# Attention phase: row-max units run up to two head groups ahead, with new group, turn and loop scheduling

A Trainium2 kernel in raw Bass, reviewed for correctness before it was run.

## The reference

~~~python
import numpy as np
import jax
import jax.numpy as jnp
def _softmax(x, axis=-1):
    return jax.nn.softmax(x, axis=axis)
def _gelu(x):
    return jax.nn.gelu(x, approximate=True)
def _silu(x):
    return jax.nn.silu(x)
def _sigmoid(x):
    return jax.nn.sigmoid(x)
def _layernorm(x, axis=-1, eps=1e-05):
    m = jnp.mean(x, axis=axis, keepdims=True)
    v = jnp.var(x, axis=axis, keepdims=True)
    return (x - m) / jnp.sqrt(v + eps)
def _scatter_add(tgt, idx, src, axis=0):
    return tgt.at[idx].add(src)
def _segment_sum(src, seg, n):
    return jax.ops.segment_sum(src, seg, n)
kernel_name = 'mk_recurrent_d1_jaxref_r4_1ab953'
def setup_inputs(seed: int=0):
    np.random.seed(seed)
    _w = jnp.asarray
    def _L0_attn_setup():
        import jax, jax.numpy as jnp
        import numpy as np
        D_MODEL = 256
        NUM_HEADS = 16
        HEAD_DIM = D_MODEL // NUM_HEADS
        SCALE = float(np.sqrt(HEAD_DIM))
        def _xavier(key, shape):
            fan_out, fan_in = shape
            lim = float(np.sqrt(6.0 / (fan_in + fan_out)))
            return jax.random.uniform(key, shape, jnp.float32, -lim, lim)
        key = jax.random.key(seed)
        kx, kqkv, ko = jax.random.split(key, 3)
        B, T = (2, 512)
        x = jax.random.normal(kx, (B, T, D_MODEL), jnp.float32)
        W_qkv = _xavier(kqkv, (3 * D_MODEL, D_MODEL))
        b_qkv = jnp.zeros((3 * D_MODEL,), jnp.float32)
        W_o = _xavier(ko, (D_MODEL, D_MODEL))
        b_o = jnp.zeros((D_MODEL,), jnp.float32)
        return {'x': x, 'W_qkv': W_qkv, 'b_qkv': b_qkv, 'W_o': W_o, 'b_o': b_o}
    _L0_attn_in = _L0_attn_setup()
    def _L0_ffn_setup():
        import jax, jax.numpy as jnp
        import numpy as np
        E = 16
        K = 4
        NG = 4
        TG = 2
        SCALE = 2.5
        NORM_TOPK = True
        H = 256
        I = 128
        SH_I = I * 2
        B, S = (2, 512)
        key = jax.random.key(seed)
        ks = jax.random.split(key, 9)
        def w(k, shape, fan_in):
            return jax.random.normal(k, shape, jnp.float32) * (1.0 / np.sqrt(fan_in))
        return {'hidden_states': jax.random.normal(ks[0], (B, S, H), jnp.float32), 'gate_w': w(ks[1], (E, H), H), 'gate_bias': jnp.zeros((E,), jnp.float32), 'Wg': w(ks[2], (E, I, H), H), 'Wu': w(ks[3], (E, I, H), H), 'Wd': w(ks[4], (E, H, I), I), 'Ws_g': w(ks[5], (SH_I, H), H), 'Ws_u': w(ks[6], (SH_I, H), H), 'Ws_d': w(ks[7], (H, SH_I), SH_I)}
    _L0_ffn_in = _L0_ffn_setup()
    _d = {'L0_attn_x': _L0_attn_in['x'], 'L0_attn_W_qkv': _L0_attn_in['W_qkv'], 'L0_attn_b_qkv': _L0_attn_in['b_qkv'], 'L0_attn_W_o': _L0_attn_in['W_o'], 'L0_attn_b_o': _L0_attn_in['b_o'], 'L0_ffn_gate_w': _L0_ffn_in['gate_w'], 'L0_ffn_gate_bias': _L0_ffn_in['gate_bias'], 'L0_ffn_Wg': _L0_ffn_in['Wg'], 'L0_ffn_Wu': _L0_ffn_in['Wu'], 'L0_ffn_Wd': _L0_ffn_in['Wd'], 'L0_ffn_Ws_g': _L0_ffn_in['Ws_g'], 'L0_ffn_Ws_u': _L0_ffn_in['Ws_u'], 'L0_ffn_Ws_d': _L0_ffn_in['Ws_d']}
    _x0 = _d['L0_attn_x']
    _d['L0_attn_x'] = jax.random.normal(jax.random.fold_in(jax.random.key(seed), 1), (4, 1024, 256), dtype=_x0.dtype)
    del _x0
    return _d
def reference(L0_attn_x, L0_attn_W_qkv, L0_attn_b_qkv, L0_attn_W_o, L0_attn_b_o, L0_ffn_gate_w, L0_ffn_gate_bias, L0_ffn_Wg, L0_ffn_Wu, L0_ffn_Wd, L0_ffn_Ws_g, L0_ffn_Ws_u, L0_ffn_Ws_d):
    def _L0_attn_ref(x, W_qkv, b_qkv, W_o, b_o):
        import jax, jax.numpy as jnp
        import numpy as np
        D_MODEL = 256
        NUM_HEADS = 16
        HEAD_DIM = D_MODEL // NUM_HEADS
        SCALE = float(np.sqrt(HEAD_DIM))
        def _xavier(key, shape):
            fan_out, fan_in = shape
            lim = float(np.sqrt(6.0 / (fan_in + fan_out)))
            return jax.random.uniform(key, shape, jnp.float32, -lim, lim)
        B, T, C = x.shape
        qkv = x @ W_qkv.T + b_qkv
        qkv = qkv.reshape(B, T, 3, NUM_HEADS, HEAD_DIM)
        qkv = jnp.transpose(qkv, (2, 0, 3, 1, 4))
        Q, K, V = (qkv[0], qkv[1], qkv[2])
        scores = jnp.einsum('bhqd,bhkd->bhqk', Q, K) / SCALE
        attn = jax.nn.softmax(scores, axis=-1)
        out = jnp.einsum('bhqk,bhkd->bhqd', attn, V)
        out = jnp.transpose(out, (0, 2, 1, 3)).reshape(B, T, C)
        return out @ W_o.T + b_o
    def _L0_ffn_ref(hidden_states, gate_w, gate_bias, Wg, Wu, Wd, Ws_g, Ws_u, Ws_d):
        import jax, jax.numpy as jnp
        import numpy as np
        E = 16
        K = 4
        NG = 4
        TG = 2
        SCALE = 2.5
        NORM_TOPK = True
        H = 256
        I = 128
        SH_I = I * 2
        B, S = (2, 512)
        x = hidden_states
        b, s, h = x.shape
        n = b * s
        xf = x.reshape(n, h)
        logits = xf @ gate_w.T
        scores = jax.nn.sigmoid(logits)
        sfc = scores + gate_bias
        epg = E // NG
        grp = sfc.reshape(n, NG, epg)
        g_scores = jax.lax.top_k(grp, 2)[0].sum(-1)
        _, gidx = jax.lax.top_k(g_scores, TG)
        gmask = jax.nn.one_hot(gidx, NG, dtype=sfc.dtype).sum(1)
        emask = jnp.repeat(gmask, epg, axis=1)
        masked = jnp.where(emask > 0, sfc, -jnp.inf)
        _, topk_idx = jax.lax.top_k(masked, K)
        topk_w = jnp.take_along_axis(scores, topk_idx, axis=1)
        if K > 1 and NORM_TOPK:
            topk_w = topk_w / (topk_w.sum(-1, keepdims=True) + 1e-20)
        topk_w = topk_w * SCALE
        cw = (jax.nn.one_hot(topk_idx, E, dtype=topk_w.dtype) * topk_w[..., None]).sum(1)
        hg = jnp.einsum('nh,eih->nei', xf, Wg)
        hu = jnp.einsum('nh,eih->nei', xf, Wu)
        act = jax.nn.silu(hg) * hu
        y = jnp.einsum('nei,ne,ehi->nh', act, cw, Wd)
        shared = jax.nn.silu(xf @ Ws_g.T) * (xf @ Ws_u.T) @ Ws_d.T
        y = y + shared
        return (x + y.reshape(b, s, h)).astype(hidden_states.dtype)
    x = L0_attn_x
    xn = _layernorm(x, axis=-1)
    s = _L0_attn_ref(xn, L0_attn_W_qkv, L0_attn_b_qkv, L0_attn_W_o, L0_attn_b_o)
    g = _silu(_L0_ffn_ref(xn, L0_ffn_gate_w, L0_ffn_gate_bias, L0_ffn_Wg, L0_ffn_Wu, L0_ffn_Wd, L0_ffn_Ws_g, L0_ffn_Ws_u, L0_ffn_Ws_d))
    x = x + s * g
    return x
_drawn_inputs = setup_inputs
def setup_inputs(seed=0):
    import zlib
    import numpy as np
    out = dict(_drawn_inputs(seed))
    spreads = {'L0_attn_b_qkv': (0.0, 0.1), 'L0_attn_b_o': (0.0, 0.1), 'L0_ffn_gate_bias': (0.0, 0.1)}
    factors = {}
    for name, (base, spread) in spreads.items():
        noise = np.random.default_rng([zlib.crc32(name.encode()), seed]).standard_normal(out[name].shape)
        drawn = base * np.exp(spread * noise) if base else spread * noise
        out[name] = jnp.asarray(drawn.astype(out[name].dtype))
    for name, factor in factors.items():
        out[name] = (out[name] * factor).astype(out[name].dtype)
    return out
~~~

## The kernel before

This version passed the check below.

Parts that the change does not touch are left out, as marked.

~~~python
from contextlib import ExitStack
import concourse.bass as bass
from concourse import mybir
F32 = mybir.dt.float32
F32R = mybir.dt.float32r
BF16 = mybir.dt.bfloat16
ALU = mybir.AluOpType
ACT = mybir.ActivationFunctionType
AX = mybir.AxisListType
P = 128
NB, T, D = 4, 1024, 256
HEADS, HD = 16, 16
N = NB * T
TILES = N // P
TB = T // P
KC = D // P
E, TOPK, NG, TG = 16, 4, 4, 2
EPG = E // NG
I = 128
NE = E + 2
CH = 512
CT = CH // P
CPB = T // CH
HPG = 4
GROUPS = NB * HEADS // HPG
GPB = HEADS // HPG
VW = HD + 1
KT = T // P
PARTS = 3
STACK = 6 * HD
ROWS = STACK + PARTS
EPS = 1e-5
ROUTE_SCALE = 2.5
PRODUCTS = [(0, 0), (1, 0), (2, 0), (0, 1), (1, 1), (0, 2)]
def ds(start, size):
    return bass.ds(start, size)
class Link:
    def __init__(self, eng, sem, start=0):
        self.eng, self.sem, self.start, self.n = eng, sem, start, 0
    def put(self, ins):
        ins.then_inc(self.sem, 1)
        self.n += 1
    def wait(self):
        self.eng.wait_ge(self.sem, self.start + self.n)
    def __call__(self, ins):
        self.put(ins)
        self.wait()
def project_and_ffn(nc, t, scr, xg, ident):
    with ExitStack() as ctx:
        sb = lambda name, shape, dt=F32: ctx.enter_context(nc.sbuf_tensor(name, shape, dt))
        sem = lambda name: ctx.enter_context(nc.semaphore(name))
# ... lines 52 to 64 left out
        parts = sb("parts", [P, 2, PARTS, CH], BF16)
        vst = sb("vst", [P, GPB, KT, HPG, VW])
        logit = sb("logit", [P, TILES, E])
        score = sb("score", [P, TILES, E])
# ... lines 69 to 74 left out
        WG, WU, WD = 0, KC * I, 2 * KC * I
# ... lines 76 to 80 left out
        gu = ctx.enter_context(nc.psum_tensor("gu", [P, 4, 512], F32))
        yy = ctx.enter_context(nc.psum_tensor("yy", [P, 4, 512], F32))
        PASSES = [(0, 0), (1, 0), (0, 1)]
# ... lines 84 to 106 left out
        CHUNKS = N // CH
        PAIRS = NE // 2
        PAIR_STEPS = 2 * CHUNKS
        STEPS = PAIRS * PAIR_STEPS
        SPLIT_AT = 2
        QK_AT = {4 * m + 1: m for m in range(4)}
        def v_bank(k):
            return (yy, gu)[k % 4 // 2][:, 2 + k % 2]
        def tile_of(c):
            return (c % NB * CPB + c // NB) * CT
        @block.sync
        def _(sp):
# ... lines 119 to 133 left out
            for s in parts_stored:
                sp.sem_inc(s, 32)
            with sp.Fori(0, NB) as b:
                sp.wait_ge(v_copied, TB * b + TB + 4)
                sp.dma_start(scr["v"][ds(b * GPB, GPB)].rearrange("g p n -> p g n"),
# ... lines 139 to 152 left out
            load_expert(1, 1)
            with sp.Fori(1, PAIRS - 1) as pair:
                load_expert(pair + 1, 0)
                store_parts(pair, 0)
# ... lines 157 to 164 left out
        @block.gpsimd
        def _(pool):
            nc.gpsimd.memset(ident[:], 0.0).then_inc(ident_zero, 1)
            pool.wait_ge(ident_zero, 1)
            nc.gpsimd.affine_select(out=ident[:], in_=ident[:], compare_op=ALU.not_equal, fill=1.0, base=0,
                                    pattern=[[-1, P]], channel_multiplier=1).then_inc(ident_ready, 1)
            pool.sem_inc(xT_ready, 2)
            with pool.Fori(0, NB) as b:
                for half in range(CPB):
                    pool.wait_ge(xT_high, 2 * b + half + 1)
                    cols = ds((half * NB + b) * CH, CH)
                    nc.gpsimd.tensor_tensor(xT[1][:, :, cols], xTb[:, :, half * CH:(half + 1) * CH],
                                            xT[0][:, :, cols].bitcast(F32), ALU.subtract).then_inc(xT_ready, 1)
            def ffn_pair(pair, first=False):
                for q in range(PAIR_STEPS):
                    n = pair * PAIR_STEPS + q
                    if not (first and q == 0):
                        pool.wait_ge(act_high, n)
                        h = (q - 1) % 2
                        nc.gpsimd.tensor_tensor(act[1][:, h], act32[:, h], act[0][:, h].bitcast(F32),
                                                ALU.subtract).then_inc(act_low, 1)
                    if not first and q - 1 in QK_AT:
                        m = QK_AT[q - 1]
                        pool.wait_ge(qk_copied, 4 * (pair - 1) + m + 1 + 2)
                        nc.gpsimd.tensor_tensor(rest[:, m % 2], qk32[:, m % 2], parts[:, m % 2, 0], ALU.subtract)\
                            .then_inc(rest_ready, 1)
                    if not first and q - 2 in QK_AT:
                        m = QK_AT[q - 2]
                        pool.wait_ge(mid_ready, 4 * (pair - 1) + m + 1)
                        nc.gpsimd.tensor_tensor(parts[:, m % 2, 2], rest[:, m % 2], parts[:, m % 2, 1],
                                                ALU.subtract).then_inc(split_done, 1)
            ffn_pair(0, first=True)
            with pool.Fori(1, PAIRS) as pair:
                ffn_pair(pair)
            pool.wait_ge(act_high, STEPS)
            nc.gpsimd.tensor_tensor(act[1][:, 1], act32[:, 1], act[0][:, 1].bitcast(F32), ALU.subtract)\
                .then_inc(act_low, 1)
        @block.scalar
        def _(a):
# ... lines 204 to 208 left out
            def turned_x(b, last):
# ... lines 210 to 212 left out
                for half in range(CPB):
                    a.wait_ge(t_done, 2 * b + half + 2)
                    a.wait_ge(xT_ready, 2 * b + half + 1)
                    turned = yy[:, 0:KC, :] if half == 0 else gu[:, 0:KC, :]
                    nc.scalar.copy(xTb[:, :, half * CH:(half + 1) * CH], turned).then_inc(xTb_ready, 1)
                    nc.scalar.copy(xT[0][:, :, ds((half * NB + b) * CH, CH)], turned).then_inc(xT_high, 1)
                    if half == 0 and not last:
                        std(b + 1)
            std(0)
            with a.Fori(0, NB - 1) as b:
                turned_x(b, False)
            turned_x(NB - 1, True)
            def high_weights(pair, i):
                a.wait_ge(we_in[i], 16 * (pair + 1))
                if not (isinstance(pair, int) and pair == 0 and i == 0):
                    a.wait_ge(y_ready, (2 * pair + i - 1) * CHUNKS + 2)
                nc.scalar.copy(we[0][:, i], we32[:, i]).then_inc(we_high, 1)
# ... lines 230 to 233 left out
            nc.scalar.activation(score[:], logit[:], ACT.Sigmoid).then_inc(sig_ready, 1)
            def ffn_pair(pair, first=False, last=False):
                for q in range(PAIR_STEPS):
                    n = pair * PAIR_STEPS + q
                    if q == SPLIT_AT:
                        high_weights(pair, 1)
                    if q == CHUNKS + SPLIT_AT and not last:
                        high_weights(pair + 1, 0)
                    if not (first and q == 0):
                        a.wait_ge(act_done, n + 2)
                        a.wait_ge(y_ready, n)
                        nc.scalar.copy(act[0][:, (q - 1) % 2], act32[:, (q - 1) % 2]).then_inc(act_high, 1)
                    if not first and q - 1 in QK_AT:
                        m = QK_AT[q - 1]
                        a.wait_ge(qk_ready, 4 * (pair - 1) + m + 1)
                        a.wait_ge(parts_stored[m % 2], 32 * (2 * (pair - 1) + m // 2 + 1))
                        nc.scalar.activation(qk32[:, m % 2], gu[:, 2 + m % 2], ACT.Identity, bias=bqk[:, m:m + 1])
                        nc.scalar.activation(parts[:, m % 2, 0], gu[:, 2 + m % 2], ACT.Identity,
                                             bias=bqk[:, m:m + 1]).then_inc(qk_copied, 1)
                    if not first and q - 2 in QK_AT:
                        m = QK_AT[q - 2]
                        a.wait_ge(rest_ready, 4 * (pair - 1) + m + 1)
# ... lines 256 to 258 left out
                    nc.scalar.activation(sg[:, q % 2], gu[:, 0], ACT.Silu).then_inc(silu_done, 1)
            ffn_pair(0, first=True)
            with a.Fori(1, PAIRS - 1) as pair:
                ffn_pair(pair)
            ffn_pair(PAIRS - 1, last=True)
            a.wait_ge(act_done, STEPS + 2)
            a.wait_ge(y_ready, STEPS)
            nc.scalar.copy(act[0][:, 1], act32[:, 1]).then_inc(act_high, 1)
        @block.vector
        def _(v):
# ... lines 269 to 274 left out
            LN_LINKS = 12
            def layernorm(b):
# ... lines 277 to 299 left out
                v.wait_ge(xn_ready, b + 1)
                assert link.n == LN_LINKS, link.n
            def add_rank(link, vals, cmp, count, width, d):
                n = width - d
# ... lines 304 to 358 left out
            layernorm(0)
            with v.Fori(0, NB - 1) as b:
                v.wait_ge(x_rest, 16 * b + 16)
                layernorm(b + 1)
# ... lines 363 to 369 left out
            def add_y(pair, q):
# ... lines 371 to 379 left out
                ins.then_inc(y_added, 1)
            def ffn_pair(pair, link=None, last=False):
                for q in range(PAIR_STEPS):
                    n = pair * PAIR_STEPS + q
                    if q == SPLIT_AT:
                        low_weights(pair, 1)
                    if q == CHUNKS + SPLIT_AT and not last:
                        low_weights(pair + 1, 0)
                    v.wait_ge(silu_done, n + 1 + 1)
                    v.wait_ge(u_ready, n + 1)
                    v.wait_ge(y_ready, n + 1)
                    nc.vector.tensor_tensor(act32[:, q % 2], sg[:, q % 2], gu[:, 1], ALU.mult)\
                        .then_inc(act_done, 1)
                    if not (link and q == 0):
                        add_y(pair, q)
                    if link and q > 0:
                        add_rank(link, sfc[:], beats[:], rank[:], E, q)
            low_weights(0, 0)
# ... lines 398 to 405 left out
            v.wait_ge(cw_ready, 2)
            with v.Fori(1, PAIRS - 1) as pair:
                ffn_pair(pair)
            ffn_pair(PAIRS - 1, last=True)
            add_y(PAIRS, 0)
        @block.tensor
        def _(pe):
            pe.sem_inc(t_done, 1)
            pe.sem_inc(y_ready, 2)
            pe.wait_ge(ident_ready, 1)
            with pe.Fori(0, NB) as b:
                pe.wait_ge(xnb_ready, b + 1)
                for half in range(CPB):
                    turned = yy if half == 0 else gu
                    for k in range(CT):
                        for c in range(KC):
                            ins = nc.tensor.transpose(turned[:, c, k * P:(k + 1) * P],
                                                      xnb[:, half * CT + k, c * P:(c + 1) * P], ident[:])
                    ins.then_inc(t_done, 1)
# ... lines 425 to 436 left out
            def three_pass(out, weights, rhs):
                n = 0
                for c in range(KC):
                    for wp, xp in PASSES:
                        ins = nc.tensor.matmul(out, weights(wp, c), rhs(xp, c), start=(n == 0),
                                               stop=(n == KC * len(PASSES) - 1))
                        n += 1
                return ins
            def ffn_pair(pair, first=False):
                for q in range(PAIR_STEPS):
                    n = pair * PAIR_STEPS + q
                    if q % CHUNKS == 0:
                        pe.wait_ge(we_ready, 2 * pair + q // CHUNKS + 1 + 2)
                    c0, i = q % CHUNKS * CH, q // CHUNKS
                    for at, bank, free, count, ready in ((WG, 0, silu_done, n + 1, g_ready),
                                                         (WU, 1, act_done, n + 2, u_ready)):
                        pe.wait_ge(free, count)
                        three_pass(gu[:, bank], lambda wp, c: we[wp][:, i, at + c * I:at + (c + 1) * I],
                                   lambda xp, c: xT[xp][:, c, c0:c0 + CH]).then_inc(ready, 1)
                    if not first and q in QK_AT:
                        m = QK_AT[q]
                        pe.wait_ge(qk_copied, 4 * (pair - 1) + m + 1)
                        three_pass(gu[:, 2 + m % 2], lambda wp, c: wqk[wp][:, c, m * P:(m + 1) * P],
                                   lambda xp, c: xT[xp][:, c, ds((pair - 1) * CH, CH)]).then_inc(qk_ready, 1)
                    if not (first and q == 0):
                        down(n, q)
            def down(n, q):
                pe.wait_ge(act_low, n)
                pe.wait_ge(y_added, n)
                h, i = (q - 1) % 2, (q - 1) // CHUNKS % 2
                for k in range(CT):
                    for m, (wp, ap) in enumerate(PASSES):
                        ins = nc.tensor.matmul(yy[:, 2 * h + k // 2, (k % 2) * D:(k % 2 + 1) * D],
                                               act[ap][:, h, k * P:(k + 1) * P], we[wp][:, i, WD:WD + D],
                                               start=(m == 0), stop=(m == len(PASSES) - 1))
                ins.then_inc(y_ready, 1)
            ffn_pair(0, first=True)
            pe.wait_ge(wqk_ready, 1)
            with pe.Fori(1, PAIRS) as pair:
                ffn_pair(pair)
            down(STEPS, 0)
def attention(nc, t, scr, o_all, xin, ident, x_in):
    with ExitStack() as ctx:
        sb = lambda name, shape, dt=F32: ctx.enter_context(nc.sbuf_tensor(name, shape, dt))
        sem = lambda name: ctx.enter_context(nc.semaphore(name))
        ident16 = sb("ident16", [P, P], BF16)
        qs = sb("qs", [P, 3, HPG, T], BF16)
        ks = sb("ks", [P, 3, HPG, T], BF16)
        vg = sb("vg", [P, 3, KT, HPG, VW])
        NP = 8
        prob = sb("prob", [P, NP, CH])
        mx = sb("mx", [P, 2, TB])
        zero = sb("zero", [P, TB])
        mrest = sb("mrest", [P, 2, TB])
        mparts = sb("mparts", [P, 2, PARTS, TB], BF16)
        mrows = sb("mrows", [PARTS * TB, 2, P], BF16)
        oT = sb("oT", [P, 2, CH])
        rden = sb("rden", [P, CT, HPG])
        sp_ = ctx.enter_context(nc.psum_tensor("s_rows", [P, 2, T], F32))
        xp = ctx.enter_context(nc.psum_tensor("s_cols", [P, 2, CH], F32))
        pv = ctx.enter_context(nc.psum_tensor("pv", [P, CH], F32))
        mp = ctx.enter_context(nc.psum_tensor("turned", [P, CH], F32))
        ident16_ready = sem("ident16_ready")
        const_ready = sem("const_ready")
        stack_in = [sem(f"stack_in{u}") for u in range(3)]
        v_in = [sem(f"v_in{u}") for u in range(3)]
        s_ready, row_max = sem("s_ready"), sem("row_max")
        mx_split = sem("mx_split")
        pool_link = sem("pool_link")
        turned, turned_read = sem("turned_ready"), sem("turned_read")
        rows_in = sem("rows_in")
        x_ready, exp_done = sem("x_ready"), sem("exp_done")
        pv_done = sem("pv_done")
        pv_copied = sem("pv_copied")
        dve_link = sem("dve_link2")
        block = ctx.enter_context(nc.Block())
        STEPS = 2 * KT
        UNITS = HPG * TB
        SHARE = [3, 2, 3, 2, 3, 2, 3, 2, 3, 2, 3, 2, 2, 0, 0, 0]
        UNIT_AT = {0: (0, 0, 0), 2: (1, 0, 1), 3: (1, 1, 1)}
        TURN_AT = {4: 0, 8: 1, 11: 2, 14: 3}
        OUT_AT = 9
        STACK_DMAS = 2 * len(PRODUCTS) * CPB
        TURNS = HPG + 2
        PROLOGUE_TURNS = HPG
        def turn_of_rows(hd):
            return [0, 1, 3, 4][hd]
        def turn_of_out(qh):
            return [2, 5][qh]
        LOOPS = (GROUPS - 1) // 3
        assert LOOPS * 3 == GROUPS - 1
        @block.sync
        def _(sp):
            def load(G, u):
                for i, (qp, kp) in enumerate(PRODUCTS):
                    for side, dst, part in ((0, qs, qp), (1, ks, kp)):
                        for half in range(CPB):
                            sp.dma_start(
                                dst[i * HD:(i + 1) * HD, u, :, half * CH:(half + 1) * CH],
                                scr["qk"][ds(half * GROUPS + G, 1), side, part].rearrange(
                                    "a (j d) t -> d (a j) t", j=HPG),
                            ).then_inc(stack_in[u], 16)
                sp.dma_start(vg[:, u].rearrange("p k j w -> p (k j w)"),
                             scr["v"][ds(G, 1)].rearrange("a p n -> p (a n)")).then_inc(v_in[u], 16)
            for u in range(3):
                load(u, u)
            sp.dma_start(xin[:], t["x"].rearrange("(t p) d -> p t d", p=P)).then_inc(x_in, 16)
            with sp.Fori(0, LOOPS - 1) as it:
                for u in range(3):
                    sp.wait_ge(pv_done, STEPS * (3 * it + u + 1) + 2)
                    load(3 * it + u + 3, u)
            sp.wait_ge(pv_done, STEPS * (GROUPS - 3) + 2)
            load(GROUPS - 1, 0)
            sp.wait_ge(x_in, 16)
        @block.gpsimd
        def _(pool):
            nc.gpsimd.memset(ks[STACK:ROWS].rearrange("r u j t -> r (u j t)"), -1.0).then_inc(const_ready, 1)
            pool.wait_ge(const_ready, 3)
            pool.sem_inc(mx_split, 2)
            def split(G, hd):
                i, head = hd % 2, G * HPG + hd
                pool.wait_ge(row_max, G * UNITS + (hd + 1) * TB + 2)
                if isinstance(G, int) and G == 0:
                    if hd >= 2:
                        pool.wait_ge(turned, hd - 1)
                elif hd >= 2:
                    pool.wait_ge(turned, PROLOGUE_TURNS + TURNS * (G - 1) + turn_of_rows(hd - 2) + 1)
                else:
                    pool.wait_ge(turned, PROLOGUE_TURNS + TURNS * (G - 1))
                link = Link(pool, pool_link, head * 3)
                link(nc.gpsimd.tensor_tensor(mparts[:, i, 0], mx[:, i], zero[:], ALU.add))
                link(nc.gpsimd.tensor_tensor(mrest[:, i], mx[:, i], mparts[:, i, 0], ALU.subtract))
                link(nc.gpsimd.tensor_tensor(mparts[:, i, 1], mrest[:, i], zero[:], ALU.add))
                nc.gpsimd.tensor_tensor(mparts[:, i, 2], mrest[:, i], mparts[:, i, 1], ALU.subtract)\
                    .then_inc(mx_split, 1)
            for hd in range(HPG):
                split(0, hd)
            with pool.Fori(1, GROUPS) as G:
                for hd in range(HPG):
                    split(G, hd)
        @block.scalar
        def _(a):
            a.sem_inc(exp_done, 2)
            a.sem_inc(pv_copied, 1)
            def rows(G, u, hd, use):
                a.wait_ge(turned, use + 1)
                if not (isinstance(G, int) and G == 0 and hd == 0):
                    a.wait_ge(rows_in, 16 * (G * HPG + hd))
                nc.scalar.copy(mrows[:, hd % 2], mp[0:PARTS * TB, 0:P // 2].bitcast(BF16))\
                    .then_inc(turned_read, 1)
                a.wait_ge(turned_read, use + 2)
                a.dma_start(qs[STACK:ROWS, u, hd, :].rearrange("r (k q) -> r k q", q=P),
                            mrows[:, hd % 2]).then_inc(rows_in, 16)
            def copy_pv(G, qh):
                r = 2 * G + qh
                a.wait_ge(pv_done, (r + 1) * KT + 2)
                nc.scalar.copy(oT[:, qh], pv[:]).then_inc(pv_copied, 1)
            def group(G, u, ahead):
                use = PROLOGUE_TURNS + TURNS * G
                for s in range(STEPS):
                    for j in range(HPG):
                        n = G * (STEPS * HPG) + s * HPG + j
                        a.wait_ge(x_ready, n + 1)
                        a.wait_ge(pv_done, G * STEPS + s + 1)
                        nc.scalar.activation(prob[:, (s % 2) * HPG + j], xp[:, j % 2], ACT.Exp,
                                             scale=1.0 / HD ** 0.5).then_inc(exp_done, 1)
                        if s == KT and j == 1:
                            copy_pv(G, 0)
                    if ahead and s in TURN_AT:
                        hd = TURN_AT[s]
                        rows(G + 1, (u + 1) % 3, hd, use + turn_of_rows(hd))
                copy_pv(G, 1)
            for hd in range(HPG):
                rows(0, 0, hd, hd)
            with a.Fori(0, LOOPS) as it:
                for u in range(3):
                    group(3 * it + u, u, True)
            group(GROUPS - 1, 0, False)
        @block.vector
        def _(v):
            nc.vector.memset(pv[:], 0.0).then_inc(const_ready, 1)
            nc.vector.memset(zero[:], 0.0).then_inc(const_ready, 1)
            nc.vector.tensor_copy(ident16[:], ident[:]).then_inc(ident16_ready, 1)
            v.sem_inc(row_max, 2)
            v.sem_inc(turned_read, 1)
            def unit(G, n):
                hd, k = n // TB, n % TB
                if k == 0:
                    v.wait_ge(mx_split, G * HPG + hd + 1)
                v.wait_ge(s_ready, G * UNITS + n + 1)
                nc.vector.tensor_reduce(mx[:, hd % 2, k:k + 1], sp_[:, n % 2, :], AX.X, ALU.max)\
                    .then_inc(row_max, 1)
            def out(G, qh, use):
                link = Link(v, dve_link, 2 * G + qh)
                v.wait_ge(turned, use + 1)
                cols = mp[:].rearrange("p (k j c) -> p k j c", k=CT, j=HPG)
                link(nc.vector.reciprocal(rden[:], cols[:, :, :, HD]))
                nc.vector.tensor_tensor(
                    o_all[:, ds(G, 1), qh * CT:(qh + 1) * CT, :].rearrange("p a k (j d) -> p (a k) j d", j=HPG),
                    cols[:, :, :, 0:HD], rden[:].unsqueeze(3).broadcast_to([P, CT, HPG, HD]), ALU.mult)\
                    .then_inc(turned_read, 1)
            def group(G, ahead):
                use = PROLOGUE_TURNS + TURNS * G
                n = 0
                for s in range(STEPS):
                    if ahead:
                        for _ in range(SHARE[s]):
                            unit(G + 1, n)
                            n += 1
                    if s == OUT_AT:
                        out(G, 0, use + (turn_of_out(0) if ahead else 0))
                out(G, 1, use + (turn_of_out(1) if ahead else 1))
            for n in range(UNITS):
                unit(0, n)
            with v.Fori(0, GROUPS - 1) as G:
                group(G, True)
            group(GROUPS - 1, False)
        @block.tensor
        def _(pe):
            pe.sem_inc(pv_done, 2)
            pe.wait_ge(const_ready, 3)
            pe.wait_ge(ident16_ready, 1)
            def unit(G, u, n):
                hd, k = n // TB, n % TB
                pe.wait_ge(row_max, G * UNITS + n + 1)
                for kh in range(T // CH):
                    ins = nc.tensor.matmul(sp_[:, n % 2, kh * CH:(kh + 1) * CH],
                                           qs[0:STACK, u, hd, k * P:(k + 1) * P],
                                           ks[0:STACK, u, hd, kh * CH:(kh + 1) * CH], start=True, stop=True)
                ins.then_inc(s_ready, 1)
            def turn_rows(G, hd, use):
                pe.wait_ge(mx_split, G * HPG + hd + 1 + 2)
                pe.wait_ge(turned_read, use + 1)
                nc.tensor.transpose(mp[0:PARTS * TB, 0:P // 2].bitcast(BF16),
                                    mparts[:, hd % 2].rearrange("p s k -> p (s k)"), ident16[:])\
                    .then_inc(turned, 1)
            def turn_out(G, qh, use):
                pe.wait_ge(pv_copied, 2 * G + qh + 2)
                pe.wait_ge(turned_read, use + 1)
                for k in range(CT):
                    ins = nc.tensor.transpose(mp[:, k * P:(k + 1) * P], oT[:, qh, k * P:(k + 1) * P], ident[:])
                ins.then_inc(turned, 1)
            def scores(G, u, s, j):
                qh, k = s // KT, s % KT
                pe.wait_ge(exp_done, G * (STEPS * HPG) + s * HPG + j + 1)
                ins = nc.tensor.matmul(xp[:, j % 2], ks[0:ROWS, u, j, k * P:(k + 1) * P],
                                       qs[0:ROWS, u, j, qh * CH:(qh + 1) * CH], start=True, stop=True)
                ins.then_inc(x_ready, 1)
                return ins
            def values(G, u, s):
                qh, k = s // KT, s % KT
                pe.wait_ge(exp_done, G * (STEPS * HPG) + s * HPG + HPG + 2)
                if k == 0:
                    pe.wait_ge(pv_copied, 2 * G + qh + 1)
                for j in range(HPG):
                    ins = nc.tensor.matmul(pv[32 * j:32 * j + VW, :], vg[:, u, k, j, :],
                                           prob[:, (s % 2) * HPG + j], start=(k == 0), stop=(k == KT - 1))
                ins.then_inc(pv_done, 1)
            def group(G, u, it, ahead):
                use = PROLOGUE_TURNS + TURNS * G
                pe.wait_ge(rows_in, 16 * HPG * (G + 1))
                pe.wait_ge(v_in[u], 16 * (it + 1))
                un = (u + 1) % 3
                if ahead:
                    pe.wait_ge(stack_in[un], STACK_DMAS * 16 * (it + (2 if un == 0 else 1)))
                n = 0
                for s in range(STEPS):
                    scores(G, u, s, 0)
                    scores(G, u, s, 1)
                    for k in range(3):
                        if k == 1:
                            if s % KT:
                                values(G, u, s - 1)
                        if k == 2:
                            scores(G, u, s, 2)
                            scores(G, u, s, 3)
                        if ahead and UNIT_AT[SHARE[s]][k]:
                            unit(G + 1, un, n)
                            n += 1
                    if s % KT == KT - 1:
                        values(G, u, s)
                    if s == OUT_AT:
                        turn_out(G, 0, use + (turn_of_out(0) if ahead else 0))
                    if ahead and s in TURN_AT:
                        turn_rows(G + 1, TURN_AT[s], use + turn_of_rows(TURN_AT[s]))
                turn_out(G, 1, use + (turn_of_out(1) if ahead else 1))
            pe.wait_ge(stack_in[0], STACK_DMAS * 16)
            for hd in range(HPG):
                for k in range(TB):
                    unit(0, 0, hd * TB + k)
                if hd:
                    turn_rows(0, hd - 1, hd - 1)
            turn_rows(0, HPG - 1, HPG - 1)
            with pe.Fori(0, LOOPS) as it:
                for u in range(3):
                    group(3 * it + u, u, it, True)
            group(GROUPS - 1, 0, LOOPS, False)
def project_out(nc, t, xg, o_all, xin, ident):
    with ExitStack() as ctx:
        sb = lambda name, shape, dt=F32: ctx.enter_context(nc.sbuf_tensor(name, shape, dt))
        sem = lambda name: ctx.enter_context(nc.semaphore(name))
        wo = sb("wo_sb", [P, KC, D])
        bo = sb("bo_sb", [P, D])
        heads = sb("heads", [P, 2, CT, D])
        oT = sb("oT3", [P, 2, KC, CH])
        gate = sb("gate", [P, 2, CT, D])
        res = sb("res", [P, 2, CT, D])
        tp = ctx.enter_context(nc.psum_tensor("tp", [P, 2, KC, CH], F32))
        spj = ctx.enter_context(nc.psum_tensor("spj", [P, 2, CT, D], F32))
        w_in = sem("wo_in")
        heads_ready = sem("heads_ready")
        t_done, oT_act, oT_dve = sem("t_done3"), sem("oT_act"), sem("oT_dve")
        s_ready, s_biased = sem("s_ready3"), sem("s_biased")
        gate_ready, gated, res_ready = sem("gate_ready"), sem("gated"), sem("res_ready")
        stored = [sem(f"stored{i}") for i in range(2)]
        block = ctx.enter_context(nc.Block())
        ov = t["out"].rearrange("(c k p) d -> c p k d", p=P, k=CT)
        CHUNKS = N // CH
        @block.sync
        def _(sp):
            sp.dma_start(wo[:], t["wo"]).then_inc(w_in, 16)
            sp.dma_start(bo[:], t["bo"].to_broadcast([P, D])).then_inc(w_in, 16)
            for c in range(CHUNKS):
                sp.wait_ge(res_ready, c + 1)
                sp.dma_start(ov[c], res[:, c % 2]).then_inc(stored[c % 2], 16)
            for s in stored:
                sp.wait_ge(s, 16 * CHUNKS // 2)
        @block.gpsimd
        def _(pool):
            for c in range(CHUNKS):
                pool.wait_ge(s_biased, c + 1)
                pool.wait_ge(gate_ready, c + 1)
                nc.gpsimd.tensor_tensor(res[:, c % 2], res[:, c % 2], gate[:, c % 2], ALU.mult).then_inc(gated, 1)
        @block.scalar
        def _(a):
            def gather(c):
                b, first = c // CPB, c % CPB * CT
                if c >= 2:
                    a.wait_ge(t_done, c - 1)
                nc.scalar.copy(heads[:, c % 2].rearrange("p k (g w) -> p k g w", g=GPB),
                               o_all[:, b * GPB:(b + 1) * GPB, first:first + CT, :].rearrange("p g k w -> p k g w"))\
                    .then_inc(heads_ready, 1)
            gather(0)
            gather(1)
            for c in range(CHUNKS):
                if c >= 2:
                    a.wait_ge(gated, c - 1)
                nc.scalar.activation(gate[:, c % 2], xg[:, c * CT:(c + 1) * CT, :], ACT.Silu).then_inc(gate_ready, 1)
                a.wait_ge(t_done, c + 1)
                if c >= 2:
                    a.wait_ge(s_ready, c - 1)
                nc.scalar.copy(oT[:, c % 2, 0], tp[:, c % 2, 0]).then_inc(oT_act, 1)
                if c + 2 < CHUNKS:
                    gather(c + 2)
        @block.vector
        def _(v):
            v.wait_ge(w_in, 32)
            def finish(c):
                v.wait_ge(gated, c + 1)
                nc.vector.tensor_tensor(res[:, c % 2], res[:, c % 2], xin[:, c * CT:(c + 1) * CT, :], ALU.add)\
                    .then_inc(res_ready, 1)
            for c in range(CHUNKS):
                v.wait_ge(t_done, c + 1)
                if c >= 2:
                    v.wait_ge(s_ready, c - 1)
                nc.vector.tensor_copy(oT[:, c % 2, 1], tp[:, c % 2, 1]).then_inc(oT_dve, 1)
                if c >= 1:
                    finish(c - 1)
                v.wait_ge(s_ready, c + 1)
# ... lines 806 to 837 left out
def build(nc, t):
    with ExitStack() as ctx:
        xg = ctx.enter_context(nc.sbuf_tensor("xg", [P, TILES, D], F32))
        ident = ctx.enter_context(nc.sbuf_tensor("ident", [P, P], F32))
        scr = {
            "qk": nc.dram_tensor("qk_parts", [CPB * GROUPS, 2, PARTS, HPG * HD, CH], BF16).ap(),
            "v": nc.dram_tensor("v_ones", [GROUPS, P, KT * HPG * VW], F32).ap(),
        }
        project_and_ffn(nc, t, scr, xg, ident)
        o_all = ctx.enter_context(nc.sbuf_tensor("o_all", [P, GROUPS, TB, HPG * HD], F32))
        xin = ctx.enter_context(nc.sbuf_tensor("xin", [P, TILES, D], F32))
        x_in = ctx.enter_context(nc.semaphore("x_in"))
        attention(nc, t, scr, o_all, xin, ident, x_in)
        project_out(nc, t, xg, o_all, xin, ident)
def kernel(**inputs):
    import numpy as np
    import concourse.bacc as bacc
    from concourse.bass_utils import run_bass_kernel_spmd
    a = {k[3:]: np.asarray(v) for k, v in inputs.items()}
    def by_contraction(w):
        return np.ascontiguousarray(w.T.reshape(KC, P, -1).transpose(1, 0, 2))
    def experts(w, shared):
        w = np.concatenate([shared.reshape(-1, I, D), w])
        return w.transpose(0, 2, 1).reshape(-1, KC, P, I).transpose(0, 2, 1, 3).reshape(-1, P, KC * I)
    wd = np.concatenate([a["ffn_Ws_d"].T.reshape(-1, I, D), a["ffn_Wd"].transpose(0, 2, 1)])
    arrays = {
# ... lines 864 to 872 left out
    }
    nc = bacc.Bacc("TRN2", target_bir_lowering=False, num_devices=1)
    t = {k: nc.dram_tensor(f"{k}_dram", v.shape, F32, kind="ExternalInput").ap() for k, v in arrays.items()}
    t["out"] = nc.dram_tensor("out_dram", (N, D), F32, kind="ExternalOutput").ap()
    build(nc, t)
    r = run_bass_kernel_spmd(nc, [{f"{k}_dram": v for k, v in arrays.items()}], core_ids=[0])
    return r.results[0]["out_dram"].reshape(NB, T, D)
~~~

## The change

The change spreads the row-max units evenly at two per step. Three quarters of them go to the next head group and one quarter to the group after that, so the transposed row maxima are ready well before the scores that need them. The last value matmuls, the PSUM copy and the output turn of a group move into the first steps of the following group, which removes the drain at each group boundary. A shared `over_groups` helper unrolls the first group and the last three, and loops over the twelve between them in threes.

~~~diff
--- before.py
+++ after.py
@@ -511,21 +511,36 @@
         dve_link = sem("dve_link2")
         block = ctx.enter_context(nc.Block())
         STEPS = 2 * KT
         UNITS = HPG * TB
-        SHARE = [3, 2, 3, 2, 3, 2, 3, 2, 3, 2, 3, 2, 2, 0, 0, 0]
-        UNIT_AT = {0: (0, 0, 0), 2: (1, 0, 1), 3: (1, 1, 1)}
-        TURN_AT = {4: 0, 8: 1, 11: 2, 14: 3}
-        OUT_AT = 9
+        AHEAD = 2 * STEPS * (HPG - 1) // HPG
+        TURN_AT = {1: 0, 5: 1, 9: 2, 13: 3}
+        LAST_OUT_AT, OUT_AT = 2, 10
         STACK_DMAS = 2 * len(PRODUCTS) * CPB
+        PROLOGUE_TURNS = HPG
         TURNS = HPG + 2
-        PROLOGUE_TURNS = HPG
-        def turn_of_rows(hd):
-            return [0, 1, 3, 4][hd]
-        def turn_of_out(qh):
-            return [2, 5][qh]
-        LOOPS = (GROUPS - 1) // 3
-        assert LOOPS * 3 == GROUPS - 1
+        def turn_of_rows(G, hd):
+            if first(G):
+                return PROLOGUE_TURNS + [0, 1, 2, 4][hd]
+            return PROLOGUE_TURNS - 1 + TURNS * G + [0, 2, 3, 5][hd]
+        def turn_of_out(G, qh):
+            if exists(G + 1):
+                return PROLOGUE_TURNS - 1 + TURNS * G + (4 if qh == 0 else TURNS + 1 - (not exists(G + 2)))
+            return PROLOGUE_TURNS - 1 + TURNS * G + (1 if qh == 0 else 2)
+        LOOPS = (GROUPS - 4) // 3
+        assert LOOPS * 3 == GROUPS - 4
+        def over_groups(eng, group):
+            group(0, 0, 0)
+            with eng.Fori(0, LOOPS) as it:
+                group(3 * it + 1, 1, it)
+                group(3 * it + 2, 2, it)
+                group(3 * it + 3, 0, it + 1)
+            for G in range(GROUPS - 3, GROUPS):
+                group(G, G % 3, G // 3)
+        def first(G):
+            return isinstance(G, int) and G == 0
+        def exists(G):
+            return not isinstance(G, int) or G < GROUPS
         @block.sync
         def _(sp):
             def load(G, u):
                 for i, (qp, kp) in enumerate(PRODUCTS):
@@ -558,21 +573,24 @@
                 pool.wait_ge(row_max, G * UNITS + (hd + 1) * TB + 2)
                 if isinstance(G, int) and G == 0:
                     if hd >= 2:
                         pool.wait_ge(turned, hd - 1)
+                elif isinstance(G, int) and G == 1 and hd < 2:
+                    pool.wait_ge(turned, hd + 3)
                 elif hd >= 2:
-                    pool.wait_ge(turned, PROLOGUE_TURNS + TURNS * (G - 1) + turn_of_rows(hd - 2) + 1)
+                    pool.wait_ge(turned, turn_of_rows(G - 1, hd - 2) + 1)
                 else:
-                    pool.wait_ge(turned, PROLOGUE_TURNS + TURNS * (G - 1))
+                    pool.wait_ge(turned, turn_of_rows(G - 2, hd + 2) + 1)
                 link = Link(pool, pool_link, head * 3)
                 link(nc.gpsimd.tensor_tensor(mparts[:, i, 0], mx[:, i], zero[:], ALU.add))
                 link(nc.gpsimd.tensor_tensor(mrest[:, i], mx[:, i], mparts[:, i, 0], ALU.subtract))
                 link(nc.gpsimd.tensor_tensor(mparts[:, i, 1], mrest[:, i], zero[:], ALU.add))
                 nc.gpsimd.tensor_tensor(mparts[:, i, 2], mrest[:, i], mparts[:, i, 1], ALU.subtract)\
                     .then_inc(mx_split, 1)
-            for hd in range(HPG):
-                split(0, hd)
-            with pool.Fori(1, GROUPS) as G:
+            for G in range(2):
+                for hd in range(HPG):
+                    split(G, hd)
+            with pool.Fori(2, GROUPS) as G:
                 for hd in range(HPG):
                     split(G, hd)
         @block.scalar
         def _(a):
@@ -590,29 +608,27 @@
             def copy_pv(G, qh):
                 r = 2 * G + qh
                 a.wait_ge(pv_done, (r + 1) * KT + 2)
                 nc.scalar.copy(oT[:, qh], pv[:]).then_inc(pv_copied, 1)
-            def group(G, u, ahead):
-                use = PROLOGUE_TURNS + TURNS * G
+            def group(G, u, use):
                 for s in range(STEPS):
                     for j in range(HPG):
                         n = G * (STEPS * HPG) + s * HPG + j
                         a.wait_ge(x_ready, n + 1)
                         a.wait_ge(pv_done, G * STEPS + s + 1)
                         nc.scalar.activation(prob[:, (s % 2) * HPG + j], xp[:, j % 2], ACT.Exp,
                                              scale=1.0 / HD ** 0.5).then_inc(exp_done, 1)
-                        if s == KT and j == 1:
+                        if j == 1 and s == 0 and not first(G):
+                            copy_pv(G - 1, 1)
+                        if j == 1 and s == KT:
                             copy_pv(G, 0)
-                    if ahead and s in TURN_AT:
+                    if s in TURN_AT and exists(G + 1):
                         hd = TURN_AT[s]
-                        rows(G + 1, (u + 1) % 3, hd, use + turn_of_rows(hd))
-                copy_pv(G, 1)
+                        rows(G + 1, (u + 1) % 3, hd, turn_of_rows(G, hd))
             for hd in range(HPG):
                 rows(0, 0, hd, hd)
-            with a.Fori(0, LOOPS) as it:
-                for u in range(3):
-                    group(3 * it + u, u, True)
-            group(GROUPS - 1, 0, False)
+            over_groups(a, group)
+            copy_pv(GROUPS - 1, 1)
         @block.vector
         def _(v):
             nc.vector.memset(pv[:], 0.0).then_inc(const_ready, 1)
             nc.vector.memset(zero[:], 0.0).then_inc(const_ready, 1)
@@ -625,33 +641,31 @@
                     v.wait_ge(mx_split, G * HPG + hd + 1)
                 v.wait_ge(s_ready, G * UNITS + n + 1)
                 nc.vector.tensor_reduce(mx[:, hd % 2, k:k + 1], sp_[:, n % 2, :], AX.X, ALU.max)\
                     .then_inc(row_max, 1)
-            def out(G, qh, use):
+            def out(G, qh):
                 link = Link(v, dve_link, 2 * G + qh)
-                v.wait_ge(turned, use + 1)
+                v.wait_ge(turned, turn_of_out(G, qh) + 1)
                 cols = mp[:].rearrange("p (k j c) -> p k j c", k=CT, j=HPG)
                 link(nc.vector.reciprocal(rden[:], cols[:, :, :, HD]))
                 nc.vector.tensor_tensor(
                     o_all[:, ds(G, 1), qh * CT:(qh + 1) * CT, :].rearrange("p a k (j d) -> p (a k) j d", j=HPG),
                     cols[:, :, :, 0:HD], rden[:].unsqueeze(3).broadcast_to([P, CT, HPG, HD]), ALU.mult)\
                     .then_inc(turned_read, 1)
-            def group(G, ahead):
-                use = PROLOGUE_TURNS + TURNS * G
-                n = 0
+            def group(G, u, use):
                 for s in range(STEPS):
-                    if ahead:
-                        for _ in range(SHARE[s]):
-                            unit(G + 1, n)
-                            n += 1
+                    for n in (2 * s, 2 * s + 1):
+                        X, n = (G + 1, n + TB) if n < AHEAD else (G + 2, n - AHEAD)
+                        if exists(X):
+                            unit(X, n)
+                    if s == LAST_OUT_AT and not first(G):
+                        out(G - 1, 1)
                     if s == OUT_AT:
-                        out(G, 0, use + (turn_of_out(0) if ahead else 0))
-                out(G, 1, use + (turn_of_out(1) if ahead else 1))
-            for n in range(UNITS):
-                unit(0, n)
-            with v.Fori(0, GROUPS - 1) as G:
-                group(G, True)
-            group(GROUPS - 1, False)
+                        out(G, 0)
+            for n in range(UNITS + TB):
+                unit(n // UNITS, n % UNITS)
+            over_groups(v, group)
+            out(GROUPS - 1, 1)
         @block.tensor
         def _(pe):
             pe.sem_inc(pv_done, 2)
             pe.wait_ge(const_ready, 3)
@@ -669,11 +683,11 @@
                 pe.wait_ge(turned_read, use + 1)
                 nc.tensor.transpose(mp[0:PARTS * TB, 0:P // 2].bitcast(BF16),
                                     mparts[:, hd % 2].rearrange("p s k -> p (s k)"), ident16[:])\
                     .then_inc(turned, 1)
-            def turn_out(G, qh, use):
+            def turn_out(G, qh):
                 pe.wait_ge(pv_copied, 2 * G + qh + 2)
-                pe.wait_ge(turned_read, use + 1)
+                pe.wait_ge(turned_read, turn_of_out(G, qh) + 1)
                 for k in range(CT):
                     ins = nc.tensor.transpose(mp[:, k * P:(k + 1) * P], oT[:, qh, k * P:(k + 1) * P], ident[:])
                 ins.then_inc(turned, 1)
             def scores(G, u, s, j):
@@ -691,47 +705,43 @@
                 for j in range(HPG):
                     ins = nc.tensor.matmul(pv[32 * j:32 * j + VW, :], vg[:, u, k, j, :],
                                            prob[:, (s % 2) * HPG + j], start=(k == 0), stop=(k == KT - 1))
                 ins.then_inc(pv_done, 1)
-            def group(G, u, it, ahead):
-                use = PROLOGUE_TURNS + TURNS * G
-                pe.wait_ge(rows_in, 16 * HPG * (G + 1))
-                pe.wait_ge(v_in[u], 16 * (it + 1))
-                un = (u + 1) % 3
-                if ahead:
-                    pe.wait_ge(stack_in[un], STACK_DMAS * 16 * (it + (2 if un == 0 else 1)))
-                n = 0
+            def group(G, u, use):
                 for s in range(STEPS):
+                    if s == 0:
+                        pe.wait_ge(rows_in, 16 * HPG * (G + 1))
+                    if s == 1:
+                        pe.wait_ge(v_in[u], 16 * (use + 1))
                     scores(G, u, s, 0)
                     scores(G, u, s, 1)
-                    for k in range(3):
-                        if k == 1:
-                            if s % KT:
-                                values(G, u, s - 1)
-                        if k == 2:
-                            scores(G, u, s, 2)
-                            scores(G, u, s, 3)
-                        if ahead and UNIT_AT[SHARE[s]][k]:
-                            unit(G + 1, un, n)
-                            n += 1
-                    if s % KT == KT - 1:
-                        values(G, u, s)
+                    if s > 0:
+                        values(G, u, s - 1)
+                    elif not first(G):
+                        values(G - 1, (u + 2) % 3, STEPS - 1)
+                    scores(G, u, s, 2)
+                    scores(G, u, s, 3)
+                    for n in (2 * s, 2 * s + 1):
+                        X, ahead, n = (G + 1, 1, n + TB) if n < AHEAD else (G + 2, 2, n - AHEAD)
+                        if exists(X):
+                            if n == 0:
+                                pe.wait_ge(stack_in[(u + 2) % 3], STACK_DMAS * 16 * (use + (1 if u == 0 else 2)))
+                            unit(X, (u + ahead) % 3, n)
+                    if s == LAST_OUT_AT and not first(G):
+                        turn_out(G - 1, 1)
                     if s == OUT_AT:
-                        turn_out(G, 0, use + (turn_of_out(0) if ahead else 0))
-                    if ahead and s in TURN_AT:
-                        turn_rows(G + 1, TURN_AT[s], use + turn_of_rows(TURN_AT[s]))
-                turn_out(G, 1, use + (turn_of_out(1) if ahead else 1))
-            pe.wait_ge(stack_in[0], STACK_DMAS * 16)
-            for hd in range(HPG):
-                for k in range(TB):
-                    unit(0, 0, hd * TB + k)
-                if hd:
-                    turn_rows(0, hd - 1, hd - 1)
-            turn_rows(0, HPG - 1, HPG - 1)
-            with pe.Fori(0, LOOPS) as it:
-                for u in range(3):
-                    group(3 * it + u, u, it, True)
-            group(GROUPS - 1, 0, LOOPS, False)
+                        turn_out(G, 0)
+                    if s in TURN_AT and exists(G + 1):
+                        turn_rows(G + 1, TURN_AT[s], turn_of_rows(G, TURN_AT[s]))
+            for n in range(UNITS + TB):
+                if n % UNITS == 0:
+                    pe.wait_ge(stack_in[n // UNITS], STACK_DMAS * 16)
+                unit(n // UNITS, n // UNITS, n % UNITS)
+                if n % TB == TB - 1 and n >= TB:
+                    turn_rows(0, n // TB - 1, n // TB - 1)
+            over_groups(pe, group)
+            values(GROUPS - 1, (GROUPS - 1) % 3, STEPS - 1)
+            turn_out(GROUPS - 1, 1)
 def project_out(nc, t, xg, o_all, xin, ident):
     with ExitStack() as ctx:
         sb = lambda name, shape, dt=F32: ctx.enter_context(nc.sbuf_tensor(name, shape, dt))
         sem = lambda name: ctx.enter_context(nc.semaphore(name))
~~~

## The check

The check is the build for the chip, then a run in the instruction-level simulator with its race detector on. The run must end, and the outputs must be finite and agree with the reference within bounds. The ways it can end:

A. it passes
B. a data race: two accesses to the same memory (SBUF, PSUM or DRAM) that nothing orders, a PSUM bank conflict among them
C. a semaphore race: a wait that different increments can meet, or an increment or clear that is not ordered with a wait and can change what the wait sees
D. deadlock or hang: instructions wait on each other for ever, whether the build finds the cycle, the simulator stops, or the run times out
E. NaN or inf turns up in an output or on the way
F. wrong values: finite, but they differ from the reference by more than the check allows
G. a read of memory that was never written or still holds another tile's data, or an access out of bounds
H. the build refuses the kernel: no space, an operand or instruction that the hardware rules do not allow, or a check of the builder such as low-precision accumulation
I. the chip stops the program with an error

## The review, before the run

Constants: GROUPS = 16, STEPS = 16, UNITS = 32, TB = KT = 8, AHEAD = 24, STACK_DMAS = 24. One group's stack load therefore adds 384 to its `stack_in`.

**Group coverage.** `LOOPS = (GROUPS - 4) // 3` is 4 (it was 5). `over_groups` runs group 0, then 1..12 in the loop, then 13..15. The `use` argument equals G // 3 in every call. This is right for the scalar, vector and tensor engines.

**Stack loads (least trusted).** The sync block does not use `over_groups`, and the diff does not touch it. The hunk offsets confirm this: +15 on both sides of it. It still reads `with sp.Fori(0, LOOPS - 1) as it:` with `load(3 * it + u + 3, u)`, followed by `sp.wait_ge(pv_done, STEPS * (GROUPS - 3) + 2)` and `load(GROUPS - 1, 0)`.
- With the old LOOPS = 5, the loop had four trips and loaded groups 3..14.
- With LOOPS = 4 it has three trips and loads groups 3..11. The tail then loads 15. Groups 12, 13 and 14 are never loaded.

The consumer is `pe.wait_ge(stack_in[(u + 2) % 3], STACK_DMAS * 16 * (use + (1 if u == 0 else 2)))`.
- In group 10 (it = 3, u = 1, use = 3) at s = 12, PE needs `stack_in[0]` >= 384 * 5 = 1920.
- Slot 0 has received groups 0, 3, 6 and 9, which gives 1536.
- The only further load of slot 0 is group 15. SP holds it until `pv_done` >= 16 * 13 + 2 = 210.
- When PE stops, it has issued values through step 11 of group 10, so `pv_done` reaches at most 2 + 160 + 12 = 174.

PE waits for SP and SP waits for PE. Vector then waits on `s_ready`, scalar on `x_ready` and Pool on `row_max`. Nothing else increments `stack_in`.

**Could something else fail earlier, in groups 0..10?**
- `stack_in` formula: loads needed for G + 2 are (G + 2) // 3 + 1, which matches for u = 0, 1 and 2. `v_in[u]` at s = 1 needs use + 1 loads, which also matches.
- Slot reuse: load(G + 2) waits for `pv_done` 16G + 2, which is `values(G - 1, ..., STEPS - 1)` in group G at s = 0. That is the last read of the slot.
- Turn numbering: group 0 uses 4, 5, 6, 7 (out), 8. Group 1 uses 9, 10 (out of group 0), 11, 12, 13 (out), 14. `turn_of_rows` and `turn_of_out` give the same numbers, and the tail gives 93, 94, 95.
- `mparts` reuse: Pool waits for the turn of the head two before. At G = 2 the general formula gives 6 and 8, the same as the first-group formula.
- `mx` reuse: `mx_split` >= G * HPG + hd + 1 still means that the head two before was split. Units stay in global order, so `row_max`, `s_ready` and the parity of `sp_` hold.
- `prob`: the exp at global step g waits for `pv_done` >= g + 1, so values of g - 2 are done. PE issues those at step g - 1.
- `pv`: `copy_pv(G - 1, 1)` waits for 16G + 2. `values(G, 0)` at s = 1 waits for `pv_copied` >= 2G + 1. Ordered, with no cycle.
- `oT`: each copy follows the earlier turn by way of later PE increments that scalar waits on.
- `mp` and `rden`: uses alternate through `turned` and `turned_read`, one at a time.
- `rows_in`: at most one row DMA is in flight. PE waits for 64 * (G + 1) at s = 0.
- Prologue: 40 units, with turns at n = 15, 23, 31 and 39. Each split is satisfiable by then.
- PSUM: 4 + 2 + 1 + 1 banks, unchanged. The new `LOOPS` assertion holds (12 == 12).

No race, uninitialised read or build refusal shows before group 10. Numerics are untouched.

Chances: A 2%, B 3%, C 1%, D 90%, E 0.5%, F 1%, G 1%, H 1%, I 0.5%.

Forecast: D

## The result

The version deadlocked.

~~~text
DeadlockException: Deadlock detected!
simulate(): machine quiescent with 6 timeline(s) still parked — deadlock:
  core 0 I-10588: parked on SemWait { wait: SyncWait { sync_type: semaphore, id: 150, ant_name: Some("row_max"), wait_mode: sem_ge_reg, wait_value: None, wait_reg: Some("Pool_tmp_3852") }, receive_overhead_ns: 8 }
  core 0 I-10654: parked on SemWait { wait: SyncWait { sync_type: semaphore, id: 143, ant_name: Some("stack_in0"), wait_mode: sem_ge_reg, wait_value: None, wait_reg: Some("PE_tmp_7924") }, receive_overhead_ns: 12 }
  core 0 I-3744: parked on SemWait { wait: SyncWait { sync_type: semaphore, id: 158, ant_name: Some("pv_done"), wait_mode: sem_ge_imm, wait_value: Some(210), wait_reg: None }, receive_overhead_ns: 0 }
  core 0 I-4555: parked on SemWait { wait: SyncWait { sync_type: semaphore, id: 156, ant_name: Some("x_ready"), wait_mode: sem_ge_reg, wait_value: None, wait_reg: Some("Activation_tmp_4551") }, receive_overhead_ns: 4 }
  core 0 I-6452: parked on SemWait { wait: SyncWait { sync_type: semaphore, id: 149, ant_name: Some("s_ready"), wait_mode: sem_ge_reg, wait_value: None, wait_reg: Some("DVE_tmp_6449") }, receive_overhead_ns: 7 }
  core 0 I-6454: parked on DeviceAcquire { device: Engine { engine: DVE, component: WAIT_STAGE }, role: OTHER, parts: DeviceParts { mask: 65535, mode: 0 } }
  Core 0: PE waits for SP, SP waits for PE.
  The program has branches, so an instruction said to be still to come may never run.
  Core 0: PE is stuck at I-10654 (FusedRegOps, just before kernel.py:677): stack_in0 (Sem143) is 1536 and must be >= 1920. SP I-3744 (DMACopy, kernel.py:549) would add 16, but SP is stuck at it; 23 more instructions would add to it.
  Core 0: SP is stuck at I-3744 (DMACopy, kernel.py:549): pv_done (Sem158) is 174 and must be >= 210. PE I-7479 (Matmult, kernel.py:706) adds 1 on each pass of its loop, and PE is stuck in that loop at I-10654; 96 more instructions would add to it.
  Core 0: PL is stuck at I-10588 (FusedRegOps, just before kernel.py:584): row_max (Sem150) is 386 and must be >= 394. DVE I-6301 (TensorReduce, kernel.py:643) adds 1 on each pass of its loop, and DVE is stuck in that loop at I-6452; 151 more instructions would add to it.
  Core 0: ACT is stuck at I-4555 (RegisterAlu, just before kernel.py:618): x_ready (Sem156) is 692 and must be >= 693. PE I-7466 (Matmult, kernel.py:696) adds 1 on each pass of its loop, and PE is stuck in that loop at I-10654; 383 more instructions would add to it.
[cut]
~~~

## The repair

A later version passed the same check. Against the failing version:

~~~diff
--- before.py
+++ after.py
@@ -550,19 +550,19 @@
                                 dst[i * HD:(i + 1) * HD, u, :, half * CH:(half + 1) * CH],
                                 scr["qk"][ds(half * GROUPS + G, 1), side, part].rearrange(
                                     "a (j d) t -> d (a j) t", j=HPG),
                             ).then_inc(stack_in[u], 16)
                 sp.dma_start(vg[:, u].rearrange("p k j w -> p (k j w)"),
                              scr["v"][ds(G, 1)].rearrange("a p n -> p (a n)")).then_inc(v_in[u], 16)
             for u in range(3):
                 load(u, u)
             sp.dma_start(xin[:], t["x"].rearrange("(t p) d -> p t d", p=P)).then_inc(x_in, 16)
-            with sp.Fori(0, LOOPS - 1) as it:
+            with sp.Fori(0, LOOPS) as it:
                 for u in range(3):
                     sp.wait_ge(pv_done, STEPS * (3 * it + u + 1) + 2)
                     load(3 * it + u + 3, u)
             sp.wait_ge(pv_done, STEPS * (GROUPS - 3) + 2)
             load(GROUPS - 1, 0)
             sp.wait_ge(x_in, 16)
         @block.gpsimd
         def _(pool):
             nc.gpsimd.memset(ks[STACK:ROWS].rearrange("r u j t -> r (u j t)"), -1.0).then_inc(const_ready, 1)
~~~

## Why

**The lines.** The change sets `LOOPS = (GROUPS - 4) // 3`. With GROUPS = 16 that is 4, where it was 5. `LOOPS` now means the trips of `over_groups`, which takes groups 1..12 in its loop and unrolls groups 0 and 13..15. The sync block does not use `over_groups`. It keeps `with sp.Fori(0, LOOPS - 1) as it:` around `load(3 * it + u + 3, u)`, and then runs `load(GROUPS - 1, 0)`.

- Before the change, four trips loaded groups 3..14 and the tail loaded 15.
- After it, three trips load groups 3..11 and the tail still loads 15. No line loads groups 12, 13 or 14.

The new assertion `assert LOOPS * 3 == GROUPS - 4` holds (12 == 12). It checks the consumer loop only.

**The two queues in code order.** On PE, group 10 (fourth trip of the loop, it = 3, first of its three calls: `3 * it + 1`, u = 1, use = 3) reaches s = 12. At that step it issues `values(G, u, s - 1)` and the four scores. Next comes the first unit of group 12, guarded by `pe.wait_ge(stack_in[(u + 2) % 3], STACK_DMAS * 16 * (use + (1 if u == 0 else 2)))`. One load adds 24 * 16 = 384, so slot 0 must hold 384 * 5 = 1920. All later `pv_done` increments come after this wait.

On SP, the last trip loads group 11. The next wait is `sp.wait_ge(pv_done, STEPS * (GROUPS - 3) + 2)`, which is 16 * 13 + 2 = 210. The only remaining load of slot 0, group 15, comes after it.

**The message.** Slot 0 has received groups 0, 3, 6 and 9, so `stack_in0` is 4 * 384 = 1536 against 1920. `pv_done` is 2 + 160 + 12 = 174 against 210. PE waits for SP and SP waits for PE, as the tool says. The other parked engines follow from this:

- `row_max` is 386 = 2 + 12 * 32, so the units of groups 0..11 are done. Pool wants 394, the first head of group 12.
- `x_ready` is 692 = 640 + 13 * 4, so the scores through s = 12 are done. ACT wants 693.
- DVE waits on `s_ready` for a unit PE has not issued.

**The repair.** Its single changed line is `with sp.Fori(0, LOOPS) as it:`. Four trips again load groups 3..14. The fourth trip waits for `pv_done` 162, 178 and 194. PE produces these at s = 0 of groups 10, 11 and 12, and needs the loads at s = 12 of those same groups. The tail wait of 210 falls in the same way in group 13. Every load can therefore start before PE blocks on it.

This is a cure. It supplies the missing data and leaves every wait and target as it was, and the later version passed the check. No other line was changed, so the unit spread, the turn numbering and the moved `copy_pv` and `values` calls were not at fault.

**Not settled.** The tool output is cut. What the program would have computed had the `stack_in` wait been weaker is not run.

## On a chip

It would hang on a chip as well: two engines each wait for a semaphore value that only the other can bring about, and the missing loads are absent from the program whatever the timing. The Trainium skill, "Debugging Trainium Hangs", lists an unsatisfiable set of semaphore waits as a cause of kernel hangs; the rest follows from the code, and a chip run is not run.

## The review in hindsight

The review was right in letter and cause. The deciding step was to leave the changed helper and look for other users of the redefined constant: "The sync block does not use `over_groups`, and the diff does not touch it." It then counted trips with both values of `LOOPS` and found that groups 12, 13 and 14 have no load.

It went on to place the stop at group 10, s = 12, with 1536 against 1920 and `pv_done` at 174 against 210. The tool printed exactly these four semaphore values, and its `x_ready` of 692 agrees with that group and step. Naming the next load of slot 0 and the wait in front of it made this a proven cycle rather than only a missing load.

One real weakness is that the `oT` point was closed in words, without a quoted wait or a worked count. The repaired version's pass bears it out, but the review itself did not show it.

## What to carry to other kernels

When a change gives a loop-count constant a new meaning, find every use of it, above all in engine blocks that the diff leaves alone. For each producer and consumer, list the items the full program covers, including the prologue and the unrolled tail, and compare the two lists. An assertion on the constant proves only the loop it was written for. Where an item is missing, follow the consumer's wait to the next increment of that semaphore and see what that increment waits for.
